# A change to a kernel

A Trainium2 kernel in raw Bass. Each change is traced through the code before it is run; then its result is given, and at the end why.

## The inputs

The reference program's inputs, by name, type and shape:

~~~text
x: float32 [32, 32, 512]
ctx_768: float32 [32, 257, 384]
mask_BxS2_bk0: bool [32, 257]
L0_xattn_ln_x_g: float32 [384]
L0_xattn_ln_x_b: float32 [384]
L0_xattn_ln_l_g: float32 [512]
L0_xattn_ln_l_b: float32 [512]
L0_xattn_qn_g: float32 [64]
L0_xattn_kn_g: float32 [64]
L0_xattn_Wq: float32 [512, 512]
L0_xattn_Wkv: float32 [1024, 384]
L0_xattn_Wlkv: float32 [1024, 512]
L0_xattn_Wo: float32 [512, 512]
L0_xattn_bo: float32 [512]
L0_attn_W: float32 [1536, 512]
L0_attn_b: float32 [1536]
L0_ffn_router_w: float32 [8, 512]
L0_ffn_lora_down: float32 [8, 16, 512]
L0_ffn_lora_up: float32 [8, 512, 16]
L1_xattn_Wq: float32 [512, 512]
L1_xattn_bq: float32 [512]
L1_xattn_Wk: float32 [384, 512]
L1_xattn_bk: float32 [512]
L1_xattn_Wv: float32 [384, 512]
L1_xattn_bv: float32 [512]
L1_xattn_Wo: float32 [512, 512]
L1_xattn_bo: float32 [512]
L1_attn_Wq1: float32 [512, 512]
L1_attn_Wk1: float32 [512, 512]
L1_attn_Wq2: float32 [512, 512]
L1_attn_Wk2: float32 [512, 512]
L1_attn_Wv: float32 [512, 512]
L1_attn_Wout: float32 [512, 512]
L1_ffn_router_w: float32 [8, 512]
L1_ffn_wg: float32 [8, 1024, 512]
L1_ffn_wu: float32 [8, 1024, 512]
L1_ffn_wd: float32 [8, 512, 1024]
~~~

## The kernel

This version passes the check below. Parts that the changes do not touch are left out, as marked.

~~~python
from contextlib import ExitStack
# ... lines 2 to 8 stand in the diff
ds = bass.ds
P = 128
B, S, D = 32, 32, 512
SC, DC = 257, 384
CK, XK = D // P, DC // P
TOK = B * S
NT = TOK // P
BPT = P // S
FULL = SC - 1
# ... lines 18 to 21 left out
E1, INTER = 8, 1024
IK = INTER // P
EPS = 1e-5
WS = 16.0
# ... lines 26 to 30 left out
WAT = {}
# ... lines 32 to 36 left out
EXPERT = 2 * CK * INTER + IK * D
STAGE = 2048
VCOLS = [("lng", CK), ("lnb", CK), ("lxg", XK), ("lxb", XK), ("qg", 1), ("kg", 1), ("bqk0", 2 * CK),
         ("bq1", CK), ("bk1", CK), ("bv1", CK)]
VAT = {}
_at = 0
for _n, _c in VCOLS:
    VAT[_n] = _at
    _at += _c
VTOTAL = _at
# ... lines 47 to 53 stand in the diff
    def begin(self, engine, *names):
        for name in names:
            engine.sem_inc(self[name], self.starts[name])
    def passed(self, engine, who):
        engine.sem_inc(self[f"{self.stage}_{who}_passed"], 1)
# ... lines 59 to 62 left out
def product(pe, out, left, right, first=True, last=True):
    lh, ll = left
    rh, rl = right
    pe.matmul(out, lh, rh, start=first, stop=False)
    pe.matmul(out, lh, rl, start=False, stop=False)
    return pe.matmul(out, ll, rh, start=False, stop=last)
class Norm:
    def __init__(self, sig, name, work):
        self.sig = sig
        self.stat, self.rstd, self.done = sig[name + "_stat"], sig[name + "_rstd"], sig[name + "_norm"]
        self.w = work
    def stats(self, dve, u, n, src, rows=P):
        st, mv, _ = self.w[u]
# ... lines 76 to 80 left out
        dve.tensor_scalar(mv[0:rows, 2:3], mv[0:rows, 1:2], EPS, None, ALU.add).then_inc(self.stat, 1)
    def power(self, pool, u, n, half, rows=P):
        _, mv, rs = self.w[u]
        pool.wait_ge(self.stat, n * 3 + 3)
        pool.tensor_tensor(rs[0:rows, :], mv[0:rows, 2:3], half[0:rows, 0:1], ALU.pow).then_inc(self.rstd, 1)
    def scale(self, dve, u, n, src, y, rows=P):
# ... lines 87 to 89 left out
def stage(st, program):
# ... lines 91 to 93 left out
    nc.clear_and_free_semaphores(list(st["sig"].made.values()))
    nc.all_engine_barrier()
def perceiver(nc, d, out):
    ctx = ExitStack()
    with ctx:
        sb = lambda c, name, shape, dt=F32: c.enter_context(nc.sbuf_tensor(name, shape, dt))
        X = sb(ctx, "X", [P, NT, D])
        XT = sb(ctx, "XT", [P, 2, CK, TOK], F16)
        vecs = sb(ctx, "vecs", [P, VTOTAL])
        vecs16 = sb(ctx, "vecs16", [P, VTOTAL])
        ident = sb(ctx, "ident", [P, P])
        LG = sb(ctx, "LG", [P, NT, E1])
        mhalf = sb(ctx, "mhalf", [P, 8])
        work = [[sb(ctx, f"st{u}", [P, 6]), sb(ctx, f"mv{u}", [P, 4]), sb(ctx, f"rs{u}", [P, 1])] for u in range(2)]
        st = dict(nc=nc, d=d, out=out, sb=sb, X=X, XT=XT, LG=LG, vecs=vecs, vecs16=vecs16, ident=ident,
                  mhalf=mhalf, work=work, ctx=ctx)
        st["vlat"] = nc.dram_tensor("vlat", (TOK, 2 * D), F16, kind="Internal").ap()
        st["vrem"] = nc.dram_tensor("vrem", (B, 2 * D), F16, kind="Internal").ap()
        st["vrem1"] = nc.dram_tensor("vrem1", (B, 2 * D), F16, kind="Internal").ap()
        st["K1R"] = sb(ctx, "K1R", [P, 2, CK, B], F16)
        with ExitStack() as c12:
            st["KL"] = sb(c12, "KL", [P, 2, CK, TOK], F16)
            st["KR"] = sb(c12, "KR", [P, 2, CK, B], F16)
            st["W12"] = sb(c12, "W12", [P, 2, XK * 2 * D], F16)
            st["maskrow"] = sb(c12, "maskrow", [1, B * KEYS], BF16)
            stage(st, latents)
# ... lines 120 to 125 stand in the diff
    nc, sig, d = st["nc"], st["sig"], st["d"]
    ring = [st["sb"](c, f"{tag}_stage{i}", [P, STAGE]) for i in range(2)]
    pieces = [(a, min(STAGE, cols - a)) for a in range(0, cols, STAGE)]
    came = [sig[f"{tag}_came{i}"] for i in range(2)]
    hi_done, lo_done = sig[f"{tag}_hi"], sig[f"{tag}_lo"]
    def sync(sp):
        for n, (a, w) in enumerate(pieces):
            if n >= 2:
                sp.wait_ge(lo_done, n - 1)
            sp.dma_start(ring[n % 2][:, 0:w], d["W"][:, first + a:first + a + w]).then_inc(came[n % 2], 16)
    def scalar(act):
        for n, (a, w) in enumerate(pieces):
            act.wait_ge(came[n % 2], 16 * (n // 2 + 1))
            act.activation(dst[:, 0, base + a:base + a + w], ring[n % 2][:, 0:w], ACT.Copy, scale=WS).then_inc(hi_done, 1)
    def vector(dve):
        for n, (a, w) in enumerate(pieces):
            dve.wait_ge(came[n % 2], 16 * (n // 2 + 1))
            dve.wait_ge(hi_done, n + 1)
            dve.scalar_tensor_tensor(dst[:, 1, base + a:base + a + w], ring[n % 2][:, 0:w], WS,
                                     dst[:, 0, base + a:base + a + w], ALU.mult, ALU.subtract).then_inc(lo_done, 1)
    return sync, scalar, vector, (lo_done, len(pieces))
def latents(st):
    nc, d, sig, sb = st["nc"], st["d"], st["sig"], st["sb"]
    X, XT, KL, KR, K1R = st["X"], st["XT"], st["KL"], st["KR"], st["K1R"]
    vecs, vecs16, ident, mhalf = st["vecs"], st["vecs16"], st["ident"], st["mhalf"]
    with ExitStack() as c:
        W = sb(c, "W1", [P, 2, CK * 3 * D], F16)
# ... lines 153 to 157 left out
        LT = [sb(c, f"LT{u}", [P, 2, CK, P], F16) for u in range(2)]
# ... lines 159 to 167 left out
        pT = [c.enter_context(nc.psum_tensor(f"pT{u}", [P, D], F32)) for u in range(2)]
        pQ, pK, pV = (c.enter_context(nc.psum_tensor(n, [P, D], F32)) for n in ("pQ", "pK", "pV"))
# ... lines 170 to 172 left out
        first = load_weights(st, kvc, block, "wlat", WAT["q0"], CK * 3 * D, W)
# ... lines 174 to 204 left out
        def _(pool):
# ... lines 206 to 209 left out
            pool.affine_select(out=ident[:, :], in_=ident[:, :], compare_op=ALU.not_equal, fill=1.0, base=0,
                               pattern=[[-1, P]], channel_multiplier=1).then_inc(sig["consts"], 1)
# ... lines 212 to 319 left out
        def _(act):
# ... lines 321 to 353 left out
            act.activation(KR[:, 0, :, :], pH[1][:, 0:CK * B].rearrange("p (k n) -> p k n", k=CK), ACT.Copy,
                           scale=vecs[:, VAT["kg"]:VAT["kg"] + 1]).then_inc(sig["hT1_hi"], 1)
# ... lines 356 to 420 left out
def cross0(st):
    nc, d, sig, sb = st["nc"], st["d"], st["sig"], st["sb"]
    XT, KL, KR, vecs, ident, mhalf = st["XT"], st["KL"], st["KR"], st["vecs"], st["ident"], st["mhalf"]
    W = st["W12"][:, :, :].rearrange("p a (k n) -> p a k n", k=XK)
    SCALE = HD0 ** -0.5
    with ExitStack() as c:
# ... lines 427 to 430 left out
        LT = [sb(c, f"cLT{u}", [P, 2, XK, FULL], F16) for u in range(2)]
# ... lines 432 to 439 left out
        ones = sb(c, "cones", [1, P], BF16)
        ps = lambda n, s: c.enter_context(nc.psum_tensor(n, s, F32))
        pT, pK, pV, pKT, pP, pO = (ps(n, [P, D]) for n in ("cpT", "cpK", "cpV", "cpKT", "cpP", "cpO"))
# ... lines 443 to 446 left out
        def walk(eng, body, before=None, after=None):
# ... lines 448 to 475 left out
        def _(pool):
# ... lines 477 to 489 left out
            def before():
# ... lines 491 to 493 left out
            def body(b, u, prev, nxt):
                if nxt:
                    for i in range(2):
                        ln.power(pool, i, 2 * b + 2 + i, mhalf)
                rms(2 * b)
                rms(2 * b + 1)
                if nxt:
                    low(b + 1, 1 - u)
            walk(pool, body, before)
        @block.vector
        def _(dve):
# ... lines 505 to 512 left out
            def high(b, u):
                dve.wait_ge(sig["c0_z"], XK * b + XK + STARTS["c0_z"])
                dve.tensor_copy(LT[u][:, 0, :, :], z[:, :, :]).then_inc(sig["c0_zhi"], 1)
# ... lines 516 to 570 left out
            def body(b, u, prev, nxt):
                if nxt:
                    norm(b + 1, 1 - u)
                key(2 * b)
                key_scale(2 * b)
                value_low(2 * b, u, 0)
                if prev:
                    softmax_max(b - 1)
                gather(b, u)
                if prev:
                    softmax_scale(b - 1)
                key(2 * b + 1)
                key_low(2 * b, u, 0)
                key_scale(2 * b + 1)
                if nxt:
                    high(b + 1, 1 - u)
                value_low(2 * b + 1, u, 1)
                if prev:
                    probs_low(b - 1)
                key_low(2 * b + 1, u, 1)
                if prev:
                    out_low(b - 1)
# ... lines 593 to 639 left out
            def body(b, u, prev, nxt):
                square(2 * b)
                value_high(2 * b, u, 0)
                if prev:
                    exps(b - 1)
                square(2 * b + 1)
                key_high(2 * b, u, 0)
                if nxt:
                    affine(b + 1)
                value_high(2 * b + 1, u, 1)
                if prev:
                    probs_high(b - 1)
                key_high(2 * b + 1, u, 1)
                if prev:
                    out_high(b - 1)
# ... lines 655 to 719 left out
            def body(b, u, prev, nxt):
                pe.wait_ge(sig["c0_zlo"], b + 1 + STARTS["c0_zlo"])
                project(2 * b, u, 0, pK, 0, "c0_kh", "c0_k")
                project(2 * b, u, 0, pV, D, "c0_vlo", "c0_v")
                if prev:
                    scores(b - 1, 1 - u)
                project(2 * b + 1, u, 1, pK, 0, "c0_kh", "c0_k")
                turn_key(2 * b)
                if nxt:
                    turn_context(b + 1, 1 - u)
                project(2 * b + 1, u, 1, pV, D, "c0_vlo", "c0_v")
                if prev:
                    turn_probs(b - 1)
                turn_key(2 * b + 1)
                if prev:
                    outputs(b - 1, 1 - u)
# ... lines 736 to 741 left out
    gt, eq, rank, sel, mx, sh = w["gt"], w["eq"], w["rank"], w["sel"], w["mx"], w["sh"]
    m = lg.shape[1]
    other, own = lg.unsqueeze(2).broadcast_to([P, m, 8, 8]), lg.unsqueeze(3).broadcast_to([P, m, 8, 8])
    s = sig[name]
    base = n * 7
# ... lines 747 to 782 left out
        self.sig, self.n, self.ready, self.y, self.bank, self.LT, self.ident = sig, name, ready, y, bank, LT, ident
# ... lines 784 to 791 left out
        dst = self.LT(t, u) if callable(self.LT) else self.LT[u][:, :, :, :]
        return self.bank[u][:, :].rearrange("p (k n) -> p k n", k=CK), dst[:, 0, :, :], dst[:, 1, :, :]
    def high(self, act):
        def f(t, u):
            src, hi, _ = self.parts(t, u)
            act.wait_ge(self.sig[self.n + "_T"], t + 1)
            act.activation(hi, src, ACT.Copy).then_inc(self.sig[self.n + "_hi"], 1)
        return f
# ... lines 800 to 805 left out
def middle(st):
    nc, d, sig, sb = st["nc"], st["d"], st["sig"], st["sb"]
    X, XT, vecs16, ident, mhalf = st["X"], st["XT"], st["vecs16"], st["ident"], st["mhalf"]
    with ExitStack() as c:
        cols = WAT["q1"] + CK * D - WAT["o0"]
        W = sb(c, "W3", [P, 2, cols], F16)
# ... lines 812 to 816 left out
        LT = two("LT", [P, 2, CK, P], F16)
# ... lines 818 to 822 left out
        lg, gate, gsel = two("lg", [P, 1, 8]), two("gate", [P, 1, 8]), two("gsel", [P, 8])
        work = [gate_work(sb, c, f"mg{u}", 1) for u in range(2)]
        tri, sel = sb(c, "mtri", [P, 8, 8]), sb(c, "msel", [P, P])
# ... lines 826 to 834 left out
        hl = lambda t, *ix: (t[(slice(None), 0, *ix)], t[(slice(None), 1, *ix)])
# ... lines 836 to 856 left out
        def _(dve):
# ... lines 858 to 930 left out
            def q1_low(t, u):
                dve.wait_ge(sig["m_q1_hi"], CK * t + CK)
                for k in range(CK):
                    dst = XT[:, :, k, ds(t * P, P)]
# ... lines 935 to 1042 left out
def walk(eng, body, before=None, after=None):
# ... lines 1044 to 1052 left out
def cross1(st):
    nc, d, sig, sb = st["nc"], st["d"], st["sig"], st["sb"]
    XT, K1R, vecs, vecs16, ident = st["XT"], st["K1R"], st["vecs"], st["vecs16"], st["ident"]
    SCALE = HD1 ** -0.5 / (WS * WS)
    G = CK
    with ExitStack() as c:
        W = sb(c, "W4", [P, 2, 2 * XK * D], F16)
# ... lines 1060 to 1063 left out
        LT = [sb(c, f"dLT{u}", [P, 2, XK, FULL], F16) for u in range(2)]
# ... lines 1065 to 1072 left out
        ps = lambda n, s: c.enter_context(nc.psum_tensor(n, s, F32))
# ... lines 1074 to 1078 left out
        hl = lambda t, *ix: (t[(slice(None), 0, *ix)], t[(slice(None), 1, *ix)])
# ... lines 1080 to 1097 left out
        def _(pool):
# ... lines 1099 to 1103 left out
            def body(b, u, prev, nxt):
                if nxt:
                    low(b + 1, 1 - u)
            walk(pool, body, lambda: low(0, 0))
        @block.vector
        def _(dve):
# ... lines 1110 to 1112 left out
            def high(b, u):
                dve.wait_ge(sig[f"d_x{u}"], 8 * b + (16 - 8 * u))
                if not isinstance(b, int) or b >= 2:
                    dve.wait_ge(sig["d_v"], 2 * b - 2)
                dve.tensor_copy(LT[u][:, 0, :, :], xT[u][:, :, :]).then_inc(sig["d_xhi"], 1)
# ... lines 1118 to 1155 left out
            def out_low(b):
                dve.wait_ge(sig["d_ohi"], b + 1)
                dst = XT[:, :, :, ds(b * S, S)]
                dve.tensor_tensor(dst[:, 1, :, :], zo[:, :, :], dst[:, 0, :, :], ALU.subtract).then_inc(sig["d_olo"], 1)
            def body(b, u, prev, nxt):
                if prev:
                    softmax_max(b - 1)
                if nxt:
                    high(b + 1, 1 - u)
                key_low(b, u)
                gather(b, u)
                if prev:
                    softmax_scale(b - 1)
                value_low(2 * b, u, 0)
                if prev:
                    probs_low(b - 1)
                value_low(2 * b + 1, u, 1)
                if prev:
                    out_sum(b - 1)
                    out_low(b - 1)
# ... lines 1176 to 1180 left out
        def _(act):
# ... lines 1182 to 1202 left out
            def out_high(b):
                act.wait_ge(sig["d_z"], BPT * b + BPT + STARTS["d_z"])
                act.activation(XT[:, 0, :, ds(b * S, S)], zo[:, :, :], ACT.Copy).then_inc(sig["d_ohi"], 1)
            def body(b, u, prev, nxt):
                if prev:
                    exps(b - 1)
                key_high(b, u)
                value_high(2 * b, u, 0)
                if prev:
                    probs_high(b - 1)
                value_high(2 * b + 1, u, 1)
                if prev:
                    out_high(b - 1)
# ... lines 1216 to 1220 left out
        def _(pe):
# ... lines 1222 to 1265 left out
            def body(b, u, prev, nxt):
                if prev:
                    scores(b - 1, 1 - u)
                keys(b, u)
                values(2 * b, u, 0)
                if prev:
                    turn_probs(b - 1)
                values(2 * b + 1, u, 1)
                if prev:
                    outputs(b - 1, 1 - u)
            def after():
                scores(B - 1, (B - 1) % 2)
                turn_probs(B - 1)
                outputs(B - 1, (B - 1) % 2)
# ... lines 1280 to 1286 stand in the diff
        W = sb(c, "W5", [P, 2, cols], F16)
        w5 = lambda n, m: W[:, :, WAT[n] - WAT["o1"]:WAT[n] - WAT["o1"] + CK * m].rearrange("p a (k n) -> p a k n", k=CK)
        Wo, Wv, Wout, Wr = w5("o1", D), w5("pv", D), w5("out1", D), w5("r1", E1)
# ... lines 1290 to 1294 left out
        mT = [two(f"mT{m}", [P, 2, CK, P], F16) for m in range(MATS)]
# ... lines 1296 to 1299 left out
        banks = [c.enter_context(nc.psum_tensor(f"pl_ps{u}", [P, 4, D], F32)) for u in range(2)]
# ... lines 1301 to 1304 left out
        na, ne = Norm(sig, "p_a", st["work"]), Norm(sig, "p_e", st["work"])
        ta = Turn(sig, "p_ta", na.done, y, bT, LT, ident)
        te = Turn(sig, "p_te", ne.done, y, bT, lambda t, u: XT[:, :, :, ds(t * P, P)], ident)
        hl = lambda t, *ix: (t[(slice(None), 0, *ix)], t[(slice(None), 1, *ix)])
# ... lines 1309 to 1312 left out
        def _(sp):
            sp.dma_start(rows[:, :], d["rows"][2:3, :].broadcast_to([P, D])).then_inc(sig["p_in"], 16)
# ... lines 1315 to 1317 left out
        def _(pool):
            pool.memset(mask[:, :], 1.0 / (HD1 * HD1)).then_inc(sig["p_const"], 1)
            pool.wait_ge(sig["p_const"], 1)
            pool.affine_select(out=mask[:, :], in_=mask[:, :], compare_op=ALU.is_ge, fill=0.0, base=0,
                               pattern=[[1, P]], channel_multiplier=-1).then_inc(sig["p_const"], 1)
            pool.wait_ge(sig["p_const"], 2)
            m4 = mask[:, :].rearrange("p (b s) -> p b s", b=BPT)
            pool.affine_select(out=m4, in_=m4, compare_op=ALU.is_ge, fill=0.0, base=0,
                               pattern=[[-S, BPT], [0, S]], channel_multiplier=1).then_inc(sig["p_const"], 1)
            def rotate(m):
                def f(t, u):
# ... lines 1329 to 1331 left out
                    pool.tensor_tensor(rr[u][:, :], ra[u][:, :], rb[u][:, :], ALU.add).then_inc(sig[f"p_rr{m}"], 1)
                return f
            def pattern_low(g):
                def f(t, u):
                    pool.wait_ge(sig[f"p_pathi{g}"], t + 1)
# ... lines 1337 to 1344 stand in the diff
            dve.wait_ge(sig["p_const"], 3)
            dve.wait_ge(sig["p_in"], 32)
            def residual_o(t, u):
                dve.tensor_tensor(tile(t), tile(t), rows[:, :], ALU.add).then_inc(sig["p_xo"], 1)
                dve.wait_ge(sig["p_xo"], 2 * t + 1)
                dve.wait_ge(sig["p_o"], t + 1)
                dve.scalar_tensor_tensor(tile(t), bA[u], 1.0 / WS, tile(t), ALU.mult, ALU.add).then_inc(sig["p_xo"], 1)
                dve.wait_ge(sig["p_xo"], 2 * t + 2)
                sig.passed(dve, "dve")
# ... lines 1354 to 1367 left out
            def mat_low(m):
                def f(t, u):
                    dve.wait_ge(sig[f"p_mhi{m}"], t + 1)
                    dve.tensor_tensor(mT[m][u][:, 1, :, :], bT[u].rearrange("p (k n) -> p k n", k=CK), mT[m][u][:, 0, :, :],
                                      ALU.subtract).then_inc(sig[f"p_mlo{m}"], 1)
                return f
            def value_low(t, u):
                dve.wait_ge(sig["p_vhi"], t + 1)
                dve.scalar_tensor_tensor(v[u][:, 1, :], bA[u], 1.0 / WS, v[u][:, 0, :], ALU.mult, ALU.subtract).then_inc(sig["p_vlo"], 1)
            def pattern(g):
                def f(t, u):
# ... lines 1379 to 1382 left out
                    dve.tensor_tensor(t1[u][:, :, :], banks[u][:, :, at:at + P],
                                      mask[:, :].unsqueeze(1).broadcast_to([P, BPT, P]), ALU.mult).then_inc(sig[f"p_t{g}"], 1)
# ... lines 1385 to 1388 left out
            def out_low(t, u):
                dve.wait_ge(sig["p_yhi"], t + 1)
                dve.tensor_tensor(yT[u][:, 1, :, :], bA[u].rearrange("p (k n) -> p k n", k=CK), yT[u][:, 0, :, :],
                                  ALU.subtract).then_inc(sig["p_ylo"], 1)
            def residual_p(t, u):
                dve.wait_ge(sig["p_out"], t + 1)
                dve.scalar_tensor_tensor(tile(t), bB[u], 1.0 / WS, tile(t), ALU.mult, ALU.add).then_inc(sig["p_xp"], 1)
                dve.wait_ge(sig["p_xp"], t + 1)
# ... lines 1397 to 1402 stand in the diff
            by_pairs(dve, [residual_o, lambda t, u: na.scale(dve, u, t, tile(t), y[u][:, :]), ta.low(dve), rope(0), value_low,
                           rope(1), mat_low(0), rope(2), mat_low(1), rope(3), mat_low(2), mat_low(3)]
                     + [pattern(g) for g in range(CK)] + [out_low, residual_p,
                        lambda t, u: ne.scale(dve, u, t, tile(t), y[u][:, :]), te.low(dve), logits])
        @block.scalar
        def _(act):
            load[1](act)
            act.wait_ge(sig["p_const"], 3)
            def value_high(t, u):
                act.wait_ge(sig["p_v"], t + 1)
                act.activation(v[u][:, 0, :], bA[u], ACT.Copy, scale=1.0 / WS).then_inc(sig["p_vhi"], 1)
            def mat_high(m):
                def f(t, u):
                    act.wait_ge(sig[f"p_mT{m}"], t + 1)
                    act.activation(mT[m][u][:, 0, :, :], bT[u].rearrange("p (k n) -> p k n", k=CK), ACT.Copy).then_inc(sig[f"p_mhi{m}"], 1)
                return f
            def pattern_high(g):
                def f(t, u):
                    act.wait_ge(sig[f"p_pf{g}"], t + 1)
                    act.activation(pat[u][:, 0, g * BPT:(g + 1) * BPT, :], pf[u][:, :, :], ACT.Copy).then_inc(sig[f"p_pathi{g}"], 1)
                return f
# ... lines 1424 to 1431 stand in the diff
            def rows_times(dst, left, w, n=D):
                for k in range(CK):
                    i = product(pe, dst, left(k), hl(w, k, slice(0, n)), k == 0, k == CK - 1)
                return i
            def out_proj(t, u):
                rows_times(bA[u], lambda k: hl(XT, k, ds(t * P, P)), Wo).then_inc(sig["p_o"], 1)
            def project(m):
                dst = (bB, bC)[m % 2]
                def f(t, u):
# ... lines 1441 to 1444 left out
                    rows_times(dst[u], lambda k: hl(LT[u], k), Wm[m]).then_inc(sig[f"p_m{m}"], 1)
                return f
            def values(t, u):
                rows_times(bA[u], lambda k: hl(LT[u], k), Wv).then_inc(sig["p_v"], 1)
# ... lines 1449 to 1475 left out
            def attend(t, u):
                for g in range(CK):
                    pe.wait_ge(sig[f"p_patlo{g}"], t + 1)
                for g in range(CK):
                    for j in range(BPT):
                        h = g * BPT + j
                        i = product(pe, bA[u][j * HD1:(j + 1) * HD1, g * P:(g + 1) * P], hl(v[u], slice(h * HD1, (h + 1) * HD1)),
                                    hl(pat[u], h))
                i.then_inc(sig["p_y"], 1)
            def out_proj2(t, u):
                pe.wait_ge(sig["p_ylo"], t + 1)
                rows_times(bB[u], lambda k: hl(yT[u], k), Wout).then_inc(sig["p_out"], 1)
            def route(t, u):
                pe.wait_ge(sig["p_te_lo"], t + 1)
                rows_times(bC[u][:, 0:E1], lambda k: hl(XT, k, ds(t * P, P)), Wr, E1).then_inc(sig["p_lg"], 1)
            by_pairs(pe, [out_proj, ta.turn(pe), project(0), values, project(1), turn_mat(0), project(2), turn_mat(1), project(3),
# ... lines 1492 to 1519 stand in the diff
                for n in range(PIECES):
                    if not first or n >= RING:
# ... lines 1522 to 1621 stand in the diff
def columns(v):
    return v.reshape(-1, P).T
def rotary():
    inv = (1.0 / np.float32(10000.0) ** (np.arange(0, HD1, 2, dtype=np.float32) / np.float32(HD1))).astype(np.float32)
    freq = np.arange(S, dtype=np.float32)[:, None] * inv[None, :]
    def to_bfloat16(v):
        bits = v.view(np.uint32)
        return ((bits + np.uint32(0x7FFF) + ((bits >> 16) & np.uint32(1))) & np.uint32(0xFFFF0000)).view(np.float32)
    cos, sin = to_bfloat16(np.cos(freq)), to_bfloat16(np.sin(freq))
    both = np.concatenate([cos, cos, sin, -sin], axis=1) / np.float32(WS)
    return np.tile(both, (BPT, 1)).astype(np.float32)
def kernel(**inputs):
# ... lines 1634 to 1645 left out
    vectors = {
        "lng": columns(a["L0_xattn_ln_l_g"]), "lnb": columns(a["L0_xattn_ln_l_b"]),
        "lxg": columns(a["L0_xattn_ln_x_g"]), "lxb": columns(a["L0_xattn_ln_x_b"]),
        "qg": np.concatenate([a["L0_xattn_qn_g"]] * 2)[:, None], "kg": np.concatenate([a["L0_xattn_kn_g"]] * 2)[:, None],
# ... lines 1650 to 1652 left out
    arrays = {
        "x": a["x"].reshape(TOK, D),
        "ctx": a["ctx_768"],
        "ctxT": ctx_t[:, :, :FULL].reshape(B, XK, P, FULL).transpose(0, 2, 1, 3),
        "rem": a["ctx_768"][:, FULL, :],
        "remT": ctx_t[:, :, FULL].reshape(B, XK, P).transpose(2, 1, 0),
        "mask": a["mask_BxS2_bk0"].reshape(1, B, SC),
# ... lines 1660 to 1665 stand in the diff
    }
    nc = bacc.Bacc("TRN2", target_bir_lowering=False, num_devices=1)
    d, given = {}, {}
    for name, value in arrays.items():
        given[f"in_{name}"] = np.ascontiguousarray(value)
        d[name] = nc.dram_tensor(f"in_{name}", value.shape, mybir.dt.from_np(value.dtype), kind="ExternalInput").ap()
    out = nc.dram_tensor("out_y", (TOK, D), F32, kind="ExternalOutput").ap()
# ... lines 1673 to 1675 left out
~~~

## The check

Each version is built for the chip and then run in the instruction-level simulator with its race detector on. The run must end, and the outputs must be finite and agree with the reference within bounds. A version can fail by a data race, a semaphore race, a deadlock, NaN or inf, wrong values, a read of memory that it has not written, or a refusal by the build. The simulator fills memory that was never written with NaN and refuses most reads of bytes that still belong to an earlier tile.

## Change 1, to the kernel above

~~~diff
--- before.py
+++ after.py
@@ -2,7 +2,8 @@
 import numpy as np
 import concourse.bass as bass
 from concourse import mybir
-F32, F16, BF16, U8 = mybir.dt.float32, mybir.dt.float16, mybir.dt.bfloat16, mybir.dt.uint8
+F32, F16, BF16 = mybir.dt.float32, mybir.dt.float16, mybir.dt.bfloat16
+U8, I32 = mybir.dt.uint8, mybir.dt.int32
 ALU = mybir.AluOpType
 ACT = mybir.ActivationFunctionType
 AX = mybir.AxisListType
@@ -47,7 +48,7 @@
 STARTS = {"kh0": 1, "kh1": 1, "vl_lo": 1, "hT0_lo": 1, "hT1_lo": 1, "vlat_out0": 16, "vlat_out1": 16,
           "c0_kh": 1, "c0_vlo": 1, "c0_ktlo": 1, "c0_ss": 1, "c0_olo": 2, "c0_exp": 2, "c0_kt": 1, "c0_pt": 1,
           "c0_z": 3, "c0_zlo": 1, "d_klo": 1, "d_vlo": 1, "d_z": 1, "d_exp": 1, "d_pt": 1,
-          "e_gu": 1, "e_mf": 2, "e_x": 4}
+          "e_mf": 2, "e_x": 1, "e_ylo": 1, "e_given": 1, "e_turned": 1, "e_down": 1}
 class Signals:
     def __init__(self, nc, starts, stage):
         self.nc, self.made, self.starts, self.stage = nc, {}, starts, stage
@@ -120,6 +121,7 @@
             stage(st, cross0)
         stage(st, middle)
         stage(st, cross1)
+        st["XR"] = sb(ctx, "XR", [P, NT, 2, D], F16)
         stage(st, poly)
         stage(st, experts)
 def load_weights(st, c, block, tag, first, cols, dst, base=0):
@@ -1280,7 +1282,7 @@
             walk(pe, body, None, after)
 def poly(st):
     nc, d, sig, sb = st["nc"], st["d"], st["sig"], st["sb"]
-    X, XT, ident, mhalf, LG = st["X"], st["XT"], st["ident"], st["mhalf"], st["LG"]
+    X, XT, XR, ident, mhalf, LG = st["X"], st["XT"], st["XR"], st["ident"], st["mhalf"], st["LG"]
     MATS = 4
     with ExitStack() as c:
         cols = WAT["r1"] + CK * E1 - WAT["o1"]
@@ -1337,8 +1339,13 @@
                     ps = pat[u][:, :, g * BPT:(g + 1) * BPT, :]
                     pool.tensor_tensor(ps[:, 1, :, :], pf[u][:, :, :], ps[:, 0, :, :], ALU.subtract).then_inc(sig[f"p_patlo{g}"], 1)
                 return f
+            def rows_low(t, u):
+                pool.wait_ge(sig["p_xrhi"], t + 1)
+                sig.passed(pool, "pool")
+                dst = XR[:, ds(t, 1), :, :].rearrange("p a h n -> p (a h) n")
+                pool.tensor_tensor(dst[:, 1, :], y[u][:, :], dst[:, 0, :], ALU.subtract).then_inc(sig["p_xrlo"], 1)
             by_pairs(pool, [lambda t, u: na.power(pool, u, t, mhalf)] + [rotate(m) for m in range(MATS)]
-                     + [pattern_low(g) for g in range(CK)] + [lambda t, u: ne.power(pool, u, t, mhalf)])
+                     + [pattern_low(g) for g in range(CK)] + [lambda t, u: ne.power(pool, u, t, mhalf), rows_low])
         @block.vector
         def _(dve):
             load[2](dve)
@@ -1397,6 +1404,7 @@
                 sig.passed(dve, "dve")
                 ne.stats(dve, u, t, tile(t))
             def logits(t, u):
+                dve.wait_ge(sig["p_xrlo"], t + 1)
                 dve.wait_ge(sig["p_lg"], t + 1)
                 dve.tensor_scalar(LG[:, ds(t, 1), :].rearrange("p a e -> p (a e)"), bC[u][:, 0:E1], 1.0 / WS, None, ALU.mult)\
                    .then_inc(sig["p_lgc"], 1)
@@ -1424,8 +1432,11 @@
             def out_high(t, u):
                 act.wait_ge(sig["p_y"], t + 1)
                 act.activation(yT[u][:, 0, :, :], bA[u].rearrange("p (k n) -> p k n", k=CK), ACT.Copy).then_inc(sig["p_yhi"], 1)
+            def rows_high(t, u):
+                act.wait_ge(ne.done, t + 1)
+                act.activation(XR[:, ds(t, 1), 0, :].rearrange("p a n -> p (a n)"), y[u][:, :], ACT.Copy).then_inc(sig["p_xrhi"], 1)
             by_pairs(act, [ta.high(act), value_high] + [mat_high(m) for m in range(MATS)]
-                     + [pattern_high(g) for g in range(CK)] + [out_high, te.high(act)])
+                     + [pattern_high(g) for g in range(CK)] + [out_high, rows_high, te.high(act)])
         @block.tensor
         def _(pe):
             pe.wait_ge(*load[3])
@@ -1492,28 +1503,56 @@
                           turn_mat(2), turn_mat(3), scores(0), scores(1), attend, out_proj2, te.turn(pe), route])
 def experts(st):
     nc, d, sig, sb = st["nc"], st["d"], st["sig"], st["sb"]
-    X, XT, LG = st["X"], st["XT"], st["LG"]
-    HALF = 512
+    X, XR, LG, ident = st["X"], st["XR"], st["LG"], st["ident"]
     PIECES = 12
     PW = EXPERT // PIECES
     RING = 4
+    SLOTS = TOK // P
+    GROUPS = IK // 2
     with ExitStack() as c:
         WB = [sb(c, f"WB{i}", [P, 2, EXPERT], F16) for i in range(2)]
         ring = [sb(c, f"e_ring{i}", [P, PW]) for i in range(RING)]
-        tri, gate = sb(c, "e_tri", [P, 8, 8]), sb(c, "e_gate", [P, NT, E1])
-        sg, mf = [sb(c, f"e_sg{i}", [P, HALF]) for i in range(2)], [sb(c, f"e_mf{i}", [P, HALF]) for i in range(2)]
-        mT = sb(c, "e_mT", [P, 2, IK, HALF], F16)
+        tri, gate, gprev = sb(c, "e_tri", [P, 8, 8]), sb(c, "e_gate", [P, NT, E1]), sb(c, "e_gprev", [P, NT])
+        slots = sb(c, "e_slots", [P, SLOTS, P])
+        from0, own = sb(c, "e_from0", [P, P]), sb(c, "e_own", [P, NT])
+        place, sel16 = sb(c, "e_place", [P, NT, E1]), sb(c, "e_sel16", [P, NT, E1], F16)
+        before16, ones16, ident16 = (sb(c, f"e_{n}", [P, P], F16) for n in ("before", "ones", "ident"))
+        count, tiles, over = sb(c, "e_count", [P, E1]), sb(c, "e_tiles", [P, 2 * E1 + 1]), sb(c, "e_over", [P, 8, 8])
+        plan = sb(c, "e_plan", [P, 2 * E1 + 1], I32)
+        pick, give = sb(c, "e_pick", [P, NT, P], F16), sb(c, "e_give", [P, NT, P], F16)
+        xg = sb(c, "e_xg", [P, 2, CK, P], F16)
+        sg, mf = ([sb(c, f"e_{n}{i}", [P, 2 * P]) for i in range(2)] for n in ("sg", "mf"))
+        mT = sb(c, "e_mT", [P, 2, IK, P], F16)
+        yo = sb(c, "e_yo", [P, 2, D], F16)
         work = gate_work(sb, c, "e_g", NT)
-        pG, pU = ([c.enter_context(nc.psum_tensor(f"e_p{n}{i}", [P, HALF], F32)) for i in range(2)] for n in "GU")
-        pD = [c.enter_context(nc.psum_tensor(f"e_pD{i}", [P, HALF], F32)) for i in range(4)]
+        ps = lambda n, s=(P, 512), dt=F32: c.enter_context(nc.psum_tensor(n, list(s), dt))
+        pX = [ps(f"e_pX{i}") for i in range(2)]
+        pR = [ps(f"e_pR{i}") for i in range(2)] + pX
+        pT, pY = ps("e_pT", (P, NT * P), F16), ps("e_pY")
+        pGU = [ps(f"e_pGU{i}") for i in range(2)]
         block = c.enter_context(nc.Block())
         hl = lambda t, *ix: (t[(slice(None), 0, *ix)], t[(slice(None), 1, *ix)])
-        def walk_experts(eng, body):
+        flat = lambda a: a.rearrange("p a n -> p (a n)")
+        def number(eng, n, most):
+            return eng.value_load(plan[0:1, n:n + 1] if isinstance(n, int) else plan[0:1, ds(n, 1)], min_val=0, max_val=most)
+        def walk_experts(eng, tile, between=None):
+            def expert(e, w, nxt):
+                here, ahead = number(eng, e, SLOTS), number(eng, e + E1, 3 * E1)
+                for s in range(2):
+                    pieces = range(s * PIECES // 2, (s + 1) * PIECES // 2) if nxt else ()
+                    with eng.If(here > s):
+                        tile(ahead + s, s, e, w, pieces)
+                    if between and nxt:
+                        with eng.Else():
+                            between(ahead + s, e, w, pieces)
+                with eng.Fori(0, SLOTS - 2) as s:
+                    with eng.If(here > s + 2):
+                        tile(ahead + s + 2, s + 2, e, w, ())
             with eng.Fori(0, E1 // 2 - 1) as i:
-                body(i * 2, 0, True)
-                body(i * 2 + 1, 1, True)
-            body(E1 - 2, 0, True)
-            body(E1 - 1, 1, False)
+                expert(i * 2, 0, True)
+                expert(i * 2 + 1, 1, True)
+            expert(E1 - 2, 0, True)
+            expert(E1 - 1, 1, False)
         @block.sync
         def _(sp):
             def load(e, first):
@@ -1522,100 +1561,205 @@
                         sp.wait_ge(sig["e_wlo"], e * PIECES + n - RING + 1)
                     sp.dma_start(ring[n % RING][:, :], d["WE"][ds(e, 1), :, n * PW:(n + 1) * PW].rearrange("a p n -> p (a n)"))\
                       .then_inc(sig[f"e_came{n % RING}"], 16)
+            sp.dma_start(flat(slots[:, :, :]), d["slots"].broadcast_to([P, TOK])).then_inc(sig["e_slots"], 16)
             load(0, True)
             with sp.Fori(0, E1 - 1) as i:
                 load(i + 1, False)
-            sp.wait_ge(sig["e_x"], E1 * NT + STARTS["e_x"])
+            sp.wait_ge(sig["e_end"], NT)
             sp.dma_start(st["out"].rearrange("(t p) n -> p t n", p=P), X[:, :, :]).then_inc(sig["e_out"], 16)
             sp.wait_ge(sig["e_out"], 16)
-        def came(eng, e, n):
-            eng.wait_ge(sig[f"e_came{n % RING}"], e * (16 * PIECES // RING) + 16 * (n // RING + 1))
         @block.gpsimd
         def _(pool):
             pool.memset(tri[:, :, :], 1.0).then_inc(sig["e_const"], 1)
-            pool.wait_ge(sig["e_const"], 1)
+            pool.memset(before16[:, :], 1.0).then_inc(sig["e_const"], 1)
+            pool.memset(ones16[:, :], 1.0).then_inc(sig["e_const"], 1)
+            pool.memset(gprev[:, :], 0.0).then_inc(sig["e_const"], 1)
+            pool.memset(yo[:, :, :], 0.0).then_inc(sig["e_const"], 1)
+            pool.memset(give[:, :, :], 0.0).then_inc(sig["e_const"], 1)
+            pool.tensor_copy(ident16[:, :], ident[:, :]).then_inc(sig["e_const"], 1)
+            pool.wait_ge(sig["e_const"], 7)
             pool.affine_select(out=tri[:, :, :], in_=tri[:, :, :], compare_op=ALU.is_gt, fill=0.0, base=0,
                                pattern=[[1, 8], [-1, 8]], channel_multiplier=0).then_inc(sig["e_const"], 1)
-            def body(e, w, nxt):
-                for n in range(2 * IK):
-                    pool.wait_ge(sig["e_mhi"], 2 * IK * e + n + 1)
-                    pool.tensor_tensor(mT[:, 1, n % IK, :], mf[n % 2][:, :], mT[:, 0, n % IK, :], ALU.subtract).then_inc(sig["e_mlo"], 1)
-            walk_experts(pool, body)
+            pool.affine_select(out=before16[:, :], in_=before16[:, :], compare_op=ALU.is_gt, fill=0.0, base=0,
+                               pattern=[[1, P]], channel_multiplier=-1).then_inc(sig["e_const"], 1)
+            pool.wait_ge(sig["e_slots"], 16)
+            pool.tensor_scalar(from0[:, :], slots[:, 0, :], 1.0, None, ALU.subtract).then_inc(sig["e_own0"], 1)
+            pool.wait_ge(sig["e_own0"], 1)
+            pool.wait_ge(sig["e_plan"], 1)
+            def tile(j, s, e, w, pieces):
+                pool.wait_ge(sig["e_turned"], j + STARTS["e_turned"])
+                sig.passed(pool, "pool")
+                first = slots[:, s, 0:1] if isinstance(s, int) else slots[:, ds(s, 1), 0:1].rearrange("p a n -> p (a n)")
+                chosen = place[:, :, e:e + 1] if isinstance(e, int) else place[:, :, ds(e, 1)]
+                pool.tensor_tensor(own[:, :], chosen.rearrange("p t a -> p (t a)"), first.broadcast_to([P, NT]), ALU.subtract)\
+                    .then_inc(sig["e_own"], 1)
+                pool.wait_ge(sig["e_own"], j + 1)
+                sig.passed(pool, "pool")
+                for t in range(NT):
+                    i = pool.tensor_scalar(pick[:, t, :], from0[:, :], own[:, t:t + 1], None, ALU.is_equal)
+                i.then_inc(sig["e_pick"], 1)
+                for g in range(GROUPS):
+                    pool.wait_ge(sig["e_mhi"], j * GROUPS + g + 1)
+                    pool.tensor_tensor(mT[:, 1, 2 * g:2 * g + 2, :], mf[g % 2][:, :].rearrange("p (a n) -> p a n", a=2),
+                                       mT[:, 0, 2 * g:2 * g + 2, :], ALU.subtract).then_inc(sig["e_mlo"], 1)
+            walk_experts(pool, tile)
         @block.vector
         def _(dve):
-            sig.begin(dve, "e_mf", "e_x")
-            dve.wait_ge(sig["e_const"], 2)
+            sig.begin(dve, "e_mf", "e_x", "e_ylo")
+            dve.wait_ge(sig["e_const"], 9)
+            dve.wait_ge(sig["e_slots"], 16)
             gates(sig, dve, "e_g", 0, LG[:, :, :], tri[:, :, :], work)
+            dve.wait_ge(sig["e_g"], 7)
+            dve.tensor_copy(sel16[:, :, :], work["sel"]).then_inc(sig["e_sel16"], 1)
             gates_end(sig, dve, "e_g", 0, gate[:, :, :], work)
             dve.wait_ge(sig["e_g_gate"], 1)
             dve.tensor_scalar(gate[:, :, :], gate[:, :, :], 1.0 / WS, None, ALU.mult).then_inc(sig["e_gs"], 1)
             dve.wait_ge(sig["e_gs"], 1)
+            dve.wait_ge(sig["e_counted"], 1)
+            dve.scalar_tensor_tensor(flat(place[:, :, :]), pR[0][:, 0:NT * E1], 1.0, flat(work["sel"]), ALU.add, ALU.mult)\
+               .then_inc(sig["e_plans"], 1)
+            dve.tensor_copy(count[:, :], pR[1][:, 0:E1]).then_inc(sig["e_plans"], 1)
+            dve.wait_ge(sig["e_plans"], 2)
+            dve.tensor_tensor(over[:, :, :], count[:, :].unsqueeze(2).broadcast_to([P, E1, SLOTS]),
+                              slots[:, :, 0].unsqueeze(1).broadcast_to([P, E1, SLOTS]), ALU.is_ge).then_inc(sig["e_plans"], 1)
+            dve.wait_ge(sig["e_plans"], 3)
+            dve.tensor_reduce(tiles[:, 0:E1], over[:, :, :], AX.X, ALU.add).then_inc(sig["e_plans"], 1)
+            dve.wait_ge(sig["e_plans"], 4)
+            dve.tensor_tensor(over[:, :, :], tri[:, :, :], tiles[:, 0:E1].unsqueeze(1).broadcast_to([P, E1, E1]), ALU.mult)\
+               .then_inc(sig["e_plans"], 1)
+            dve.tensor_reduce(tiles[:, 2 * E1:2 * E1 + 1], tiles[:, 0:E1], AX.X, ALU.add).then_inc(sig["e_plans"], 1)
+            dve.wait_ge(sig["e_plans"], 6)
+            dve.tensor_reduce(tiles[:, E1:2 * E1], over[:, :, :], AX.X, ALU.add).then_inc(sig["e_plans"], 1)
+            dve.wait_ge(sig["e_plans"], 7)
+            dve.tensor_copy(plan[:, :], tiles[:, :]).then_inc(sig["e_plan"], 1)
+            dve.wait_ge(sig["e_plan"], 1)
             def split(e, w, n):
                 dve.wait_ge(sig["e_whi"], e * PIECES + n + 1)
                 a = slice(n * PW, (n + 1) * PW)
                 dve.scalar_tensor_tensor(WB[w][:, 1, a], ring[n % RING][:, :], WS, WB[w][:, 0, a], ALU.mult, ALU.subtract)\
                    .then_inc(sig["e_wlo"], 1)
-            def body(e, w, nxt):
-                for n in range(2 * IK):
-                    dve.wait_ge(sig["e_sg"], 2 * IK * e + n + 1)
-                    if n >= 2:
-                        dve.wait_ge(sig["e_mlo"], 2 * IK * e + n - 1)
-                    dve.scalar_tensor_tensor(mf[n % 2][:, :], pU[n % 2][:, :], 1.0 / WS, sg[n % 2][:, :], ALU.mult, ALU.mult)\
+            def hand_back(j, done):
+                for t in range(NT):
+                    dve.wait_ge(sig["e_back"], j * NT + t + 1)
+                    dve.scalar_tensor_tensor(X[:, t, :], pR[t % 4][:, :], gprev[:, t:t + 1], X[:, t, :], ALU.mult, ALU.add)\
+                       .then_inc(sig[done], 1)
+            def tile(j, s, e, w, pieces):
+                dve.wait_ge(sig["e_gathered"], j + 1)
+                dve.tensor_copy(xg[:, 1, :, :], pX[1][:, :].rearrange("p (k n) -> p k n", k=CK)).then_inc(sig["e_xlo"], 1)
+                hand_back(j, "e_x")
+                dve.wait_ge(sig["e_x"], j * NT + NT + STARTS["e_x"])
+                own = gate[:, :, e:e + 1] if isinstance(e, int) else gate[:, :, ds(e, 1)]
+                dve.tensor_copy(gprev[:, :].unsqueeze(2), own).then_inc(sig["e_gate"], 1)
+                dve.wait_ge(sig["e_gate"], j + 1)
+                for g in range(GROUPS):
+                    dve.wait_ge(sig["e_sg"], j * GROUPS + g + 1)
+                    dve.wait_ge(sig["e_mlo"], j * GROUPS + g)
+                    dve.scalar_tensor_tensor(mf[g % 2][:, :], pGU[g % 2][:, 2 * P:4 * P], 1.0 / WS, sg[g % 2][:, :], ALU.mult, ALU.mult)\
                        .then_inc(sig["e_mf"], 1)
-                    if nxt and n < PIECES:
-                        split(e + 1, 1 - w, n)
-                    if n % IK == IK - 1:
-                        for j in range(NT // 2):
-                            t = n // IK * (NT // 2) + j
-                            dve.wait_ge(sig["e_d"], NT * e + t + 1)
-                            dve.scalar_tensor_tensor(X[:, t, :], pD[j][:, :], gate[:, t, :][:, ds(e, 1)], X[:, t, :], ALU.mult, ALU.add)\
-                               .then_inc(sig["e_x"], 1)
+                    if pieces:
+                        split(e + 1, 1 - w, pieces[g])
+                dve.wait_ge(sig["e_yhi"], j + 1)
+                dve.tensor_tensor(yo[:, 1, :], pY[:, :], yo[:, 0, :], ALU.subtract).then_inc(sig["e_ylo"], 1)
+                for n in pieces[GROUPS:]:
+                    split(e + 1, 1 - w, n)
+            def between(j, e, w, pieces):
+                for n in pieces:
+                    split(e + 1, 1 - w, n)
             for n in range(PIECES):
                 split(0, 0, n)
-            walk_experts(dve, body)
+            walk_experts(dve, tile, between)
+            hand_back(number(dve, 2 * E1, 3 * E1), "e_end")
         @block.scalar
         def _(act):
+            sig.begin(act, "e_given")
             act.wait_ge(sig["e_g_sh"], 1)
             act.activation(work["ex"], work["sh"], ACT.Exp).then_inc(sig["e_g_ex"], 1)
             def split(e, w, n):
-                came(act, e, n)
+                act.wait_ge(sig[f"e_came{n % RING}"], e * (16 * PIECES // RING) + 16 * (n // RING + 1))
                 a = slice(n * PW, (n + 1) * PW)
                 act.activation(WB[w][:, 0, a], ring[n % RING][:, :], ACT.Copy, scale=WS).then_inc(sig["e_whi"], 1)
-            def body(e, w, nxt):
-                for n in range(2 * IK):
-                    act.wait_ge(sig["e_gu"], 2 * IK * e + n + 1 + STARTS["e_gu"])
-                    act.activation(sg[n % 2][:, :], pG[n % 2][:, :], ACT.Silu, scale=1.0 / WS).then_inc(sig["e_sg"], 1)
-                    if nxt and n < PIECES:
-                        split(e + 1, 1 - w, n)
-                    act.wait_ge(sig["e_mf"], 2 * IK * e + n + 1 + STARTS["e_mf"])
-                    act.activation(mT[:, 0, n % IK, :], mf[n % 2][:, :], ACT.Copy).then_inc(sig["e_mhi"], 1)
+            def tile(j, s, e, w, pieces):
+                act.wait_ge(sig["e_gathered"], j + 1)
+                act.activation(xg[:, 0, :, :], pX[0][:, :].rearrange("p (k n) -> p k n", k=CK), ACT.Copy).then_inc(sig["e_xhi"], 1)
+                act.wait_ge(sig["e_back"], j * NT + NT)
+                act.activation(flat(give[:, :, :]), pT[:, :], ACT.Copy).then_inc(sig["e_given"], 1)
+                for g in range(GROUPS):
+                    act.wait_ge(sig["e_gu"], j * GROUPS + g + 1)
+                    act.activation(sg[g % 2][:, :], pGU[g % 2][:, 0:2 * P], ACT.Silu, scale=1.0 / WS).then_inc(sig["e_sg"], 1)
+                    act.wait_ge(sig["e_mf"], j * GROUPS + g + 1 + STARTS["e_mf"])
+                    act.activation(mT[:, 0, 2 * g:2 * g + 2, :], mf[g % 2][:, :].rearrange("p (a n) -> p a n", a=2), ACT.Copy)\
+                       .then_inc(sig["e_mhi"], 1)
+                    if pieces:
+                        split(e + 1, 1 - w, pieces[g])
+                act.wait_ge(sig["e_down"], j + 1 + STARTS["e_down"])
+                act.activation(yo[:, 0, :], pY[:, :], ACT.Copy).then_inc(sig["e_yhi"], 1)
+                for n in pieces[GROUPS:]:
+                    split(e + 1, 1 - w, n)
+            def between(j, e, w, pieces):
+                act.wait_ge(sig["e_down"], j + STARTS["e_down"] if pieces[0] == 0 else 1)
+                for n in pieces:
+                    split(e + 1, 1 - w, n)
             for n in range(PIECES):
                 split(0, 0, n)
-            walk_experts(act, body)
+            act.wait_ge(sig["e_plan"], 1)
+            walk_experts(act, tile, between)
         @block.tensor
         def _(pe):
-            sig.begin(pe, "e_gu")
-            def body(e, w, nxt):
+            sig.begin(pe, "e_turned", "e_down")
+            pe.wait_ge(sig["e_const"], 9)
+            pe.wait_ge(sig["e_sel16"], 1)
+            pe.matmul(pR[0][:, 0:NT * E1], before16[:, :], flat(sel16[:, :, :]), start=True, stop=False)
+            for t in range(NT - 1):
+                n = NT - 1 - t
+                pe.matmul(pR[0][:, (t + 1) * E1:NT * E1].rearrange("p (t e) -> p t e", e=E1), ones16[:, :],
+                          sel16[:, t:t + 1, :].broadcast_to([P, n, E1]), start=False, stop=t == NT - 2)
+            for t in range(NT):
+                i = pe.matmul(pR[1][:, 0:E1], ones16[:, :], sel16[:, t, :], start=t == 0, stop=t == NT - 1)
+            i.then_inc(sig["e_counted"], 1)
+            pe.wait_ge(sig["e_plan"], 1)
+            def hand_back(j):
+                pe.wait_ge(sig["e_ylo"], j + STARTS["e_ylo"])
+                pe.wait_ge(sig["e_given"], j + STARTS["e_given"])
+                for t in range(NT):
+                    pe.wait_ge(sig["e_x"], j * NT + max(t - 3, 0) + STARTS["e_x"])
+                    for part in range(2):
+                        i = pe.matmul(pR[t % 4][:, :], give[:, t, :], yo[:, part, :], start=part == 0, stop=part == 1)
+                    i.then_inc(sig["e_back"], 1)
+            def tile(j, s, e, w, pieces):
+                pe.wait_ge(sig["e_pick"], j + 1)
+                pe.wait_ge(sig["e_x"], j * NT + STARTS["e_x"])
+                for part in range(2):
+                    for k in range(CK):
+                        for t in range(NT):
+                            i = pe.matmul(pX[part][:, k * P:(k + 1) * P], XR[:, t, part, k * P:(k + 1) * P], pick[:, t, :],
+                                          start=t == 0, stop=t == NT - 1)
+                i.then_inc(sig["e_gathered"], 1)
+                pe.wait_ge(sig["e_given"], j + STARTS["e_given"])
+                for t in range(NT):
+                    i = pe.transpose(pT[:, t * P:(t + 1) * P], pick[:, t, :], ident16[:, :])
+                i.then_inc(sig["e_turned"], 1)
+                pe.wait_ge(sig["e_xhi"], j + 1)
+                pe.wait_ge(sig["e_xlo"], j + 1)
+                hand_back(j)
                 wg, wu, wd = (WB[w][:, :, a * CK * INTER:(a + 1) * CK * INTER] for a in range(3))
                 wg, wu = (x.rearrange("p a (k n) -> p a k n", k=CK) for x in (wg, wu))
                 wd = wd.rearrange("p a (k n) -> p a k n", k=IK)
-                pe.wait_ge(sig["e_wlo"], PIECES * e + PIECES)
-                for n in range(2 * IK):
-                    tok, m = slice(n // IK * HALF, (n // IK + 1) * HALF), n % IK
-                    pe.wait_ge(sig["e_mf"], 2 * IK * e + n - 1 + STARTS["e_mf"])
-                    for k in range(CK):
-                        product(pe, pG[n % 2][:, :], hl(wg, k, slice(m * P, (m + 1) * P)), hl(XT, k, tok), k == 0, k == CK - 1)
-                    for k in range(CK):
-                        i = product(pe, pU[n % 2][:, :], hl(wu, k, slice(m * P, (m + 1) * P)), hl(XT, k, tok), k == 0, k == CK - 1)
+                pe.wait_ge(sig["e_wlo"], e * PIECES + PIECES)
+                for g in range(GROUPS):
+                    pe.wait_ge(sig["e_mf"], j * GROUPS + g - 1 + STARTS["e_mf"])
+                    for n, wt in enumerate((wg, wg, wu, wu)):
+                        m = 2 * g + n % 2
+                        for k in range(CK):
+                            i = product(pe, pGU[g % 2][:, n * P:(n + 1) * P], hl(wt, k, slice(m * P, (m + 1) * P)), hl(xg, k),
+                                        k == 0, k == CK - 1)
                     i.then_inc(sig["e_gu"], 1)
-                    if m == IK - 1:
-                        pe.wait_ge(sig["e_mlo"], 2 * IK * e + n + 1)
-                        for j in range(NT // 2):
-                            pe.wait_ge(sig["e_x"], NT * e + (n // IK - 1) * NT // 2 + j + 1 + STARTS["e_x"])
-                            for k in range(IK):
-                                i = product(pe, pD[j][:, :], hl(mT, k, slice(j * P, (j + 1) * P)), hl(wd, k), k == 0, k == IK - 1)
-                            i.then_inc(sig["e_d"], 1)
-            walk_experts(pe, body)
+                for k in range(IK):
+                    if k % 2 == 0:
+                        pe.wait_ge(sig["e_mlo"], j * GROUPS + k // 2 + 1)
+                    i = product(pe, pY[:, :], hl(mT, k), hl(wd, k), k == 0, k == IK - 1)
+                i.then_inc(sig["e_down"], 1)
+            walk_experts(pe, tile)
+            hand_back(number(pe, 2 * E1, 3 * E1))
 def pack(w):
     n = w.shape[0] // P
     return np.ascontiguousarray(w.reshape(n, P, w.shape[1]).transpose(1, 0, 2)).reshape(P, n * w.shape[1])
@@ -1660,6 +1804,7 @@
         "vecs": np.concatenate([vectors[n] for n, _ in VCOLS], axis=1),
         "rows": np.stack([a["L0_xattn_bo"], a["L0_attn_b"][2 * D:], a["L1_xattn_bo"]]),
         "rot": rotary(),
+        "slots": np.arange(1, TOK + 1, dtype=np.float32)[None, :],
         "W": np.concatenate([pack(weights[n]) for n, _ in WCOLS], axis=1),
         "WE": np.stack([np.concatenate([pack(a["L1_ffn_wg"][e].T), pack(a["L1_ffn_wu"][e].T), pack(a["L1_ffn_wd"][e].T)],
                                        axis=1) for e in range(E1)]),
~~~

### Trace

1. Hunks in order.
   - Dtypes: `U8, I32` are defined.
   - `STARTS`: `e_gu` goes, `e_x` drops from 4 to 1, and `e_ylo`, `e_given`, `e_turned`, `e_down` are added at 1.
   - `perceiver`: `XR` [P,8,2,512] F16, 16384 bytes per partition, is allocated before `poly`.
   - `poly`: `rows_high` (ACT, `p_xrhi`) and `rows_low` (Pool, `p_xrlo`) fill `XR` from `y[u]`; `logits` gains a wait on `p_xrlo`.
   - `experts` buffers: planning, pick/give, gather and output buffers are new, and the PSUM banks are renamed.
   - `walk_experts`: loads counts from `plan` and runs tiles under `If`.
   - SP: loads `slots`; the final wait becomes `e_end >= NT`.
   - Pool, DVE, ACT and PE: bodies are rewritten per tile, with a delayed `hand_back`.
   - Inputs: `slots` = 1..1024.

2. PSUM. `pX` takes 2 banks, the first two `pR` take 2, `pT` takes one (1024 F16 = 2048 bytes), `pY` 1 and `pGU` 2. That is 8 of 8. `pR` has four entries, of which `pR[2]`, `pR[3]` are `pX[0]`, `pX[1]`.

3. SBUF in `experts`. EXPERT is 2·4·1024 + 8·512 = 12288, so `WB` takes 98304 bytes. `e_ring`, `X`, `XT` and `XR` take 16384 each, 65536 in all. The smaller new buffers come to about 23 KB and the gate work to several KB. The total is near 195 KB, below the roughly 208 KiB usable.

4. `poly`. Can `y[u]` be rewritten while ACT or Pool still reads it? `rows_low` waits `p_xrhi` t+1, and `logits` waits `p_xrlo` t+1 on DVE before DVE starts the next pair's `scale`. ACT's `rows_high` waits `ne.done`, which depends on neither `rows_low` nor `logits`. No cycle appears, and both halves of `XR` are written before `experts`.

5. Constants. Seven Pool instructions bring `e_const` to 7, and the two `affine_select` calls take it to 9. Pool waits 7 before them; DVE and PE wait 9. `ident16`, `ones16`, `before16`, `give`, `yo` and `gprev` are all written before use.

6. Planning. `before16[p,i]` is 1 for i > p, so the first matmul counts earlier tokens within a tile. The following ones add the `ones16` sums of earlier tiles with start=False in the same bank. `place` is then rank+1 for selected tokens and 0 for the others. `over` compares the count with 1, 129, 257, ..., giving ceil(count/128). `tri[e,e']` keeps e > e', so `tiles[E1:2*E1]` is the exclusive prefix and `tiles[2*E1]` is the total, T. With 2048 assignments, T stays at or below 24 = 3·E1. Whether `gates` has `work["sel"]` finished at `e_g >= 7` sits in left-out lines, though `base = n * 7` fits it.

7. Pick. `own` is rank−128s for selected tokens and negative for the rest, and `from0` is 0..127. Each slot matches one token. Pool waits `e_turned` at j+1, with 1 from `begin`, so tile j−1 has been transposed before `pick` is overwritten. `chosen.rearrange("p t a -> p (t a)")` merges a stride-8 dimension with a size-one dimension. The printed lines do not show whether the builder accepts that.

8. Gather in tile 0. PE waits `e_pick >= 1` and `e_x >= 1`, the latter met by DVE's `begin`. Four column groups per bank are accumulated one after another. The Trainium skill's PSUM page says `first_mm` clears bits across the bank and leaves data, so a later group does not destroy a completed one. ACT and DVE copy `xg` after `e_gathered` 1. PE waits `e_xhi`, `e_xlo` before `hand_back(0)` writes `pX` as `pR[2..3]`.

9. `hand_back(0)` inside the tile. At t=0..3 PE waits `e_x >= 0 + 0 + 1`, which is met. At t=4 it waits `e_x >= 2`; DVE's call `hand_back(j, "e_x")` adds 1 after reading `pR[0]`, making it 2. At t=7 it waits 5, reached after four reads. DVE finishes with `e_x` = 9 = j·8+8+1, which is its own next wait. The banks rotate safely.

10. Middle trip, j=5. Before gathering, PE waits `e_x >= 41`, the value left by five tiles (1+40). In `hand_back(5)`, t=4 asks 42 and t=7 asks 45, all supplied by this tile's eight `e_x` increments. `give`, `yo` and `gprev` still hold tile 4: ACT rewrites `give` after `e_back >= 48`, DVE rewrites `gprev` after `e_x >= 49`, and `yo` changes only after `e_down`. The delayed write-back is consistent.

11. FFN part. PE asks `e_mf >= 4j+g-1+2`, so `pGU[g%2]` was consumed two groups back. DVE asks `e_mlo >= 4j+g`, so `mf` is free. ACT reads `sg`'s predecessor wait through `e_mf`. `pY` is reused only after the next `hand_back` waits `e_ylo`. No cycle is found.

12. Weights when a tile is skipped. `between` at s=0 makes ACT wait `e_down >= j+1`, meaning all earlier tiles are down, before it overwrites `WB[1-w]`. At s=1 it waits 1, and the s=0 branch has already ordered the reads. DVE splits follow `e_whi`. Both branches issue six pieces, so 12 per expert.

13. The final trip. After the walk PE runs `hand_back(number(pe, 2 * E1, 3 * E1))` with j=T, and DVE runs `hand_back(number(dve, 2 * E1, 3 * E1), "e_end")`. Does PE's `e_x` wait still have a supplier? In this call DVE's `.then_inc(sig[done], 1)` goes to `e_end`. Total `e_x` is therefore 1 from `begin` plus 8T from T tiles, and no other printed line raises it. PE's wait is `pe.wait_ge(sig["e_x"], j * NT + max(t - 3, 0) + STARTS["e_x"])`.

14. With T=20 as an example, `e_x` ends at 161. PE at t=0..3 asks 161 and passes, raising `e_back` to 164. At t=4 it asks 162, which never comes. DVE consumes t=0..3, raising `e_end` to 4, and then waits `e_back >= 165`, which PE would raise only after its blocked wait. SP waits `e_end >= 8`. ACT and Pool are finished. The same holds for every T, since 8T+2 exceeds 8T+1.

15. Weighing. The stall in the last `hand_back` is certain on every schedule and input, and no race or read of unwritten memory was traced ahead of it. The remaining earlier risk is a build refusal over the size-one merge or the register conditions, which no printed line supports. The forecast is that the simulator stops with PE waiting on `e_x`, DVE on `e_back` and SP on `e_end`.

Verdict before the run: it deadlocks (chance of passing: 3 in 100).

### Result

The version deadlocked.

~~~text
DeadlockException: Deadlock detected!
simulate(): machine quiescent with 10 timeline(s) still parked — deadlock:
  The program has branches, so an instruction said to be still to come may never run.
  Core 0: PE is stuck at I-13467 (Matmult, kernel.py:1726): e_x (Sem118) is 169 and must be >= 170. DVE I-7859 (TensorScalarPtr, kernel.py:1644) would have added 1, but DVE has gone past it and it hasn't run.
  Core 0: ACT is stuck at I-13490 (EventSemaphore): barrier_Pool_Activation_PE_DVE_SP_release (Sem97) is 0 and must be >= 1. PL I-13499 (EventSemaphore, just before kernel.py:95) would add 4, but comes 1 instruction after I-13498, where PL is stuck; 1 more instruction would add to it.
  Core 0: DVE is stuck at I-7951 (TensorScalarPtr, kernel.py:1644): e_back (Sem132) is 172 and must be >= 173. PE I-13468 (Matmult, kernel.py:1726) would add 1, but comes 1 instruction after I-13467, where PE is stuck; 3 more instructions would add to it.
  Core 0: PL is stuck at I-13498 (EventSemaphore, just before kernel.py:95): barrier_Pool_Activation_PE_DVE_SP_gather (Sem96) is 1 and must be >= 4. ACT I-13502 (Drain) would add 1, but comes 1 instruction after I-13490, where ACT is stuck; 6 more instructions would add to it.
  Core 0: SP is stuck at I-5889 (DMACopy, kernel.py:1569): e_
~~~

## Trying a fix

Steps 13 and 14 found it. The message's 169 and 170 are 8T+1 and 8T+2 with T=21; DVE's 172 is 168+4. The repair must let PE's last `hand_back` wait on the semaphore DVE raises there, `e_end`, which SP already uses without needing T.

~~~diff
--- before.py
+++ after.py
@@ -1718,9 +1718,12 @@
             i.then_inc(sig["e_counted"], 1)
             pe.wait_ge(sig["e_plan"], 1)
-            def hand_back(j):
+            def hand_back(j, done):
                 pe.wait_ge(sig["e_ylo"], j + STARTS["e_ylo"])
                 pe.wait_ge(sig["e_given"], j + STARTS["e_given"])
                 for t in range(NT):
-                    pe.wait_ge(sig["e_x"], j * NT + max(t - 3, 0) + STARTS["e_x"])
+                    if t < 4 or done == "e_x":
+                        pe.wait_ge(sig["e_x"], j * NT + max(t - 3, 0) + STARTS["e_x"])
+                    else:
+                        pe.wait_ge(sig[done], t - 3)
                     for part in range(2):
                         i = pe.matmul(pR[t % 4][:, :], give[:, t, :], yo[:, part, :], start=part == 0, stop=part == 1)
@@ -1741,5 +1744,5 @@
                 pe.wait_ge(sig["e_xhi"], j + 1)
                 pe.wait_ge(sig["e_xlo"], j + 1)
-                hand_back(j)
+                hand_back(j, "e_x")
                 wg, wu, wd = (WB[w][:, :, a * CK * INTER:(a + 1) * CK * INTER] for a in range(3))
                 wg, wu = (x.rearrange("p a (k n) -> p a k n", k=CK) for x in (wg, wu))
@@ -1760,5 +1763,5 @@
                 i.then_inc(sig["e_down"], 1)
             walk_experts(pe, tile)
-            hand_back(number(pe, 2 * E1, 3 * E1))
+            hand_back(number(pe, 2 * E1, 3 * E1), "e_end")
 def pack(w):
     n = w.shape[0] // P
~~~

In the last call PE asks `e_x` for 169 at t=0 to 3, which is there, then `e_end` for 1 to 4, which DVE raises after reading the same banks. `e_end` reaches 8 and SP can store. Tile calls keep their waits, and no semaphore or buffer is added. The remaining risk is a wrong value or a race in the final store that the stall hid; the traced arithmetic makes either unlikely. Chance of passing: 90 in 100.

The patched version passed the check.

The run confirms that the final write-back and the store complete with right values and no race reported; the patched version was not run on a chip. The patch cures the fault: tile calls keep their `e_x` waits, and the last call tests DVE's real progress through `e_end`. It gives up no overlap and no part of the change. "The repair must let" is too strong: PE's wait could also be met by keeping DVE's `e_x` increments.

## Why change 1 failed

A wait for at least a count passes only if enough increments of that same semaphore have come or can still come; the code settles this, because the printed lines leave no supplier. Before the change `e_x` alone served all of DVE's updates of `X` in `experts`, and both PE's waits and SP's final wait used it. A chip would hang too; the Trainium skill's page on debugging hangs lists unsatisfiable semaphore waits as a usual cause.

The trace in hindsight. The forecast was right, by the true cause. Step 13 decided it by following `.then_inc(sig[done], 1)` into the last call, and step 14's example with T=20 has the pattern that the run showed with another T.

Step 7 is false in "Each slot matches one token". A slot matches at most one: when an expert's count is not a multiple of 128, its last tile has slots that match none.

The failing run already settled step 7's doubt over `chosen.rearrange`, and step 15's over a build refusal: that version had been built when it stalled. Step 6 rested on left-out lines for `work["sel"]` at 7 and for "2048 assignments"; step 4 rested on the left-out `by_pairs` for its order of pairs.

To carry over. When a loop's last call is given a different completion semaphore, list every wait in the partner engine's matching call, and check that the old semaphore still reaches the values those waits need, above all where fewer banks than steps rotate.
